# Five attention layers on two streams, then a routed expert mixture

A Trainium2 kernel in raw Bass, and a series of changes to it. Each change is traced through the code, then its result is given.

Two streams of 256 rows pass through five attention layers per round, and the rows written to `x5_dram` then pass through a routed mixture of eight experts. Every engine walks the same `SCHEDULE` list and acts on the tuples that concern it, so one stream's projections, norms and output steps run between the score and mix steps of the other stream. The tensor engine rotates through four `BANK` and four `SLOT` tensors in PSUM and waits for the reader of the previous label before it fills one again. Sync moves the split bf16 parts from the shared buffer `SP` into `QKS[s]`, the shift rows from `MT[s]`, and the context and group loads. Counted semaphores such as `bank_filled`, `act_read`, `dve_read`, `dve_step` and `pool_step` order the engines, and `finish` closes each round.

## The inputs

The reference program's inputs, by name, type and shape:

~~~text
x: float32 [8, 256, 256]
ctx_1024: float32 [8, 256, 256]
fside_BxSxS2_0: float32 [8, 256, 256]
mask_BxS2_bf1: bool [8, 256]
mask_BxSxS2_ik1: int32 [8, 256, 256]
L0_attn_W: float32 [768, 256]
L0_attn_b: float32 [768]
L0_xattn_Wq: float32 [256, 256]
L0_xattn_Wk: float32 [256, 256]
L0_xattn_Wv: float32 [256, 256]
L0_xattn_Wo: float32 [256, 256]
L0_xattn_bo: float32 [256]
L0_xattn_g1: float32 [256]
L0_xattn_b1: float32 [256]
L0_xattn_g2: float32 [256]
L0_xattn_b2: float32 [256]
L0_ffn_n1_w: float32 [256]
L0_ffn_n2_w: float32 [256]
L0_ffn_wq: float32 [256, 256]
L0_ffn_wk: float32 [256, 256]
L0_ffn_wv: float32 [256, 256]
L0_ffn_wo: float32 [256, 256]
L0_ffn_qn_w: float32 [16]
L0_ffn_kn_w: float32 [16]
L0_ffn_gate_w: float32 [4, 256]
L0_ffn_e0_up: float32 [512, 256]
L0_ffn_e0_down: float32 [256, 512]
L0_ffn_e1_w1: float32 [512, 256]
L0_ffn_e1_w2: float32 [512, 256]
L0_ffn_e1_down: float32 [256, 512]
L0_ffn_e2_l1: float32 [512, 256]
L0_ffn_e2_l2: float32 [512, 512]
L0_ffn_e2_l3: float32 [512, 512]
L0_ffn_e2_l4: float32 [256, 512]
L0_ffn_e3_down: float32 [256, 256]
L0_ffn_e3_up: float32 [512, 256]
L0_ffn_e3_out: float32 [256, 512]
L1_attn_ln_w: float32 [256]
L1_attn_ln_b: float32 [256]
L1_attn_Wq: float32 [256, 256]
L1_attn_bq: float32 [256]
L1_attn_Wk: float32 [256, 256]
L1_attn_bk: float32 [256]
L1_attn_Wv: float32 [256, 256]
L1_attn_bv: float32 [256]
L1_attn_Wo: float32 [256, 256]
L1_attn_bo: float32 [256]
L1_xattn_wq_k: float32 [256, 256]
L1_xattn_wq_b: float32 [256]
L1_xattn_wk_k: float32 [256, 256]
L1_xattn_wk_b: float32 [256]
L1_xattn_wv_k: float32 [256, 256]
L1_xattn_wv_b: float32 [256]
L1_xattn_wo_k: float32 [256, 256]
L1_xattn_wo_b: float32 [256]
L1_ffn_wg: float32 [256, 8]
L1_ffn_w1: float32 [8, 256, 1024]
L1_ffn_b1: float32 [8, 1024]
L1_ffn_w2: float32 [8, 1024, 256]
L1_ffn_b2: float32 [8, 256]
~~~

## The kernel

This version passes the check below. Parts that the changes do not touch are left out, as marked.

~~~python
from contextlib import ExitStack
import numpy as np
import concourse.bass as bass
from concourse import mybir
F32 = mybir.dt.float32
BF16 = mybir.dt.bfloat16
I32 = mybir.dt.int32
U32 = mybir.dt.uint32
U8 = mybir.dt.uint8
ALU = mybir.AluOpType
ACT = mybir.ActivationFunctionType
AX = mybir.AxisListType
P = 128
B, S, C = 8, 256, 256
H, D = 16, 16
CC = C // P
TT = S // P
PAIRS = H // 2
LAYERS = 5
STREAMS = 2
HID = 512
E1, DFF, CAP = 8, 1024, int(1.25 * B * S / 8)
KEEP = 192
SKIP = C - KEEP
Q_PARTS = (0, 0, 1, 1, 0, 2)
K_PARTS = (0, 1, 0, 1, 2, 0)
ROWS = 16 * len(Q_PARTS)
SHIFT = 3
LOW = -1.0e30
CAUSAL = (0, 2)
SELF_LN = (1, 2, 3)
class Signal:
    def __init__(self, name, sem, known, step=1):
        self.name, self.sem, self.known, self.step, self.count = name, sem, known, step, 0
    def __call__(self, *label):
        self.count += self.step
        assert self.known["pass"] or not label or (self.name, label) not in self.known, label
        self.known[self.name, label] = self.count
        return self.sem, self.step
    def at(self, *label):
        assert not self.known["pass"] or (self.name, label) in self.known, (self.name, label)
        return self.sem, self.known.get((self.name, label), self.step)
def build(nc, t, known):
    outer = ExitStack()
    with outer:
        x5_dram = nc.dram_tensor("x5_rows", [B * S, C], F32, kind="Internal").ap()
        slots_dram = nc.dram_tensor("slot_rows", [E1 * CAP, C], F32, kind="Internal").ap()
        expert_dram = nc.dram_tensor("expert_rows", [E1 * CAP, C], F32, kind="Internal").ap()
        with ExitStack() as ctx:
            attention_layers(nc, ctx, t, known, x5_dram)
        with ExitStack() as ctx:
            routed_mixture(nc, ctx, t, known, x5_dram, slots_dram, expert_dram)
PARTS, SHIFTED, EXP = PAIRS, PAIRS + 1, PAIRS + 2
def schedule():
    def between(s, l, at=0):
        n = l + 1
        if l == 0:
            steps = [["y"], ["y1"], ["w"], ["k"], ["stat"], ["norm"], [], [], ["T"], ["q"], ["split"]]
        elif l == 1:
            steps = [["y"], ["y1"], ["yT"], ["w"], ["stat"], ["norm"], [], [], ["T"], ["q", "k"], ["again"],
                     ["inverse"], ["spread", "split"]]
        elif l == 2:
            steps = [["y"], ["y1"], ["yT"], ["w"], ["stat"], ["norm"], ["Tf"], [], [], ["gate", "e0", "route"], ["e3a"], ["down"]]
        elif l == 3:
            steps = [["y"], ["y1"], ["yT"], ["w"], ["stat"], ["norm"], [], [], ["T"], ["k", "q"], ["split"]]
        else:
            steps = [["y"], ["y1"], ["yT"], ["w"], ["stat"], ["norm"], [], ["out"]]
        layer = {"T": n, "q": n, "k": n, "v": n, "again": n, "inverse": n, "spread": n, "split": n}
        named = {"y1": ("y", s, l, 1), "Tf": ("T", s, "f", 0)}
        return {at + i: [named.get(x, (x, s, layer.get(x, l), 0)) for x in xs] for i, xs in enumerate(steps)}
    def begin(s, at=0):
        return {at: [("context", s, 0, 0), ("T", s, 0, 0)], at + 1: [("q", s, 0, 0)],
                SHIFTED: [("k", s, 0, 0), ("split", s, 0, 0)]}
    def after_experts(s, places):
        steps = [("stat", s, "f", 0), ("norm", s, "f", 0)] + [(x, s, 3, 0) for x in ("T", "q", "k", "again", "split")]
        return {p: [x] for p, x in zip(places, steps)}
    def attend(s, l, other):
        for p in range(PAIRS):
            yield ("max", s, l, p)
            yield from other.get(p, ())
        yield ("parts", s, l, 0)
        yield from other.get(PARTS, ())
        yield ("v", s, l, 0)
        yield ("shift", s, l, 0)
        yield ("v read", s, l, 0)
        yield from other.get(SHIFTED, ())
        for p in range(PAIRS):
            yield ("exp", s, l, p)
            if p >= 2:
                yield ("mix", s, l, p - 2)
            yield from other.get(EXP + p, ())
        yield ("mix", s, l, PAIRS - 2)
        yield ("mix", s, l, PAIRS - 1)
    def experts(s, other, names):
        places = PLACES[len(names)]
        for n, (name, e) in enumerate(names):
            yield (name, s, 2, e)
            for k in places[n]:
                yield from other.get(k, ())
    FIRST = [("e2a", 0), ("e3b", 0), ("e2b", 0), ("down", 3), ("e2c", 0), ("e1a", 0), ("down", 2), ("e1b", 0),
             ("down", 1)]
    SECOND = [("e0", 0), ("e2a", 0), ("e3a", 0), ("down", 0), ("e2b", 0), ("e3b", 0), ("e2c", 0), ("down", 3),
              ("e1a", 0), ("down", 2), ("e1b", 0), ("down", 1)]
    PLACES = {9: [[0, 1], [2], [3], [4, 5], [6], [9], [], [], []],
              12: [[0], [1], [3], [4], [5], [6, 7], [8], [], [], [], [], []]}
    order = []
    for steps in begin(0).values():
        order += steps
    order += attend(0, 0, begin(1))
    order += attend(1, 0, between(0, 0))
    for l in (1, 2):
        order += attend(0, l, between(1, l - 1))
        order += attend(1, l, between(0, l))
    kept = {k: [x for x in v if x[0] not in ("e0", "e3a", "down")] for k, v in between(1, 2, 0).items()}
    order += experts(0, kept, FIRST)
    order += experts(1, after_experts(0, (0, 1, 3, 4, 5, 6, 7)), SECOND)
    order += attend(0, 3, after_experts(1, (0, 1, 3, 4, 5, PARTS, EXP)))
    order += attend(1, 3, between(0, 3))
    order += attend(0, 4, between(1, 3))
    order += attend(1, 4, between(0, 4))
    for _, steps in sorted(between(1, 4).items()):
        order += steps
    return order
def attention_layers(nc, ctx, t, known, x5_dram):
    def sb(name, shape, dt=F32):
        return ctx.enter_context(nc.sbuf_tensor(name, shape, dt))
    work = []
    def signal(name, step=1):
        sem = ctx.enter_context(nc.semaphore(name))
        work.append(sem)
        return Signal(name, sem, known, step)
# ... lines 132 to 158 left out
    X = [sb(f"x{s}", [P, TT, C]) for s in range(STREAMS)]
    HB = [sb(f"h{s}", [P, TT, C]) for s in range(STREAMS)]
    HT = [sb(f"hT{s}", [P, CC, S]) for s in range(STREAMS)]
    T = [sb(f"t{s}", [P, TT, C]) for s in range(STREAMS)]
    QK = [sb(f"qk{s}", [P, 2, CC, S]) for s in range(STREAMS)]
    SP = sb("split", [P, 6, CC * S], BF16)
    QKS = [sb(f"stack{s}", [ROWS + SHIFT, H // 2, 2, 2, S], BF16) for s in range(STREAMS)]
    V = [sb(f"v{s}", [P, TT, H, 32]) for s in range(STREAMS)]
    GP = [sb(f"gp{s}", [P, TT, S]) for s in range(STREAMS)]
    NQ = [sb(f"nq{s}", [P, TT, S], BF16) for s in range(STREAMS)]
    NK = [sb(f"nk{s}", [P, TT, S], BF16) for s in range(STREAMS)]
    PR = sb("probs", [P, 5, 2, TT, S])
    HIDDEN = [PR[:, k, :, :, :].rearrange("p a b c -> p (a b) c") for k in range(5)]
# ... lines 172 to 175 left out
    ST = [sb(f"st{s}", [P, TT, 6]) for s in range(STREAMS)]
    MV = [sb(f"mv{s}", [P, TT, 2]) for s in range(STREAMS)]
    VE = [sb(f"ve{s}", [P, 2, TT]) for s in range(STREAMS)]
    RSTD = [sb(f"rstd{s}", [P, 2, TT]) for s in range(STREAMS)]
    MX = [sb(f"mx{s}", [P, H, TT]) for s in range(STREAMS)]
    MB = [sb(f"max_parts{s}", [P, TT, 2, SHIFT, H // 2], BF16) for s in range(STREAMS)]
    MT = [sb(f"mT{s}", [SHIFT * H, S], BF16) for s in range(STREAMS)]
    RS = [sb(f"rs{s}", [P, TT, H]) for s in range(STREAMS)]
    NR = [sb(f"nr{s}", [P, TT, 2 * H]) for s in range(STREAMS)]
    NT = [sb(f"nT{s}", [2 * H, S]) for s in range(STREAMS)]
    GT = [sb(f"gt{s}", [P, 10, TT, 4]) for s in range(STREAMS)]
    GM = [sb(f"gmx{s}", [P, 6, TT]) for s in range(STREAMS)]
    SLOT = [ctx.enter_context(nc.psum_tensor(f"slot{i}", [P, TT, S], F32)) for i in range(4)]
    BANK = [ctx.enter_context(nc.psum_tensor(f"bank{i}", [P, 2, S], F32)) for i in range(4)]
# ... lines 190 to 208 left out
    consts_in = ctx.enter_context(nc.semaphore("consts_in"))
    weights_in = [ctx.enter_context(nc.semaphore(f"weights_in{l}")) for l in range(LAYERS + 1)]
    arrived = ctx.enter_context(nc.semaphore("arrived"))
    rounds_ended = ctx.enter_context(nc.semaphore("rounds_ended"))
    released = ctx.enter_context(nc.semaphore("released"))
    COL = {n: i for i, n in enumerate(
        ["g1", "b1", "g2", "b2", "n1", "n2", "lw", "lb", "bqA", "bkA", "bqD", "bkD", "bqE", "bkE", "qn"])}
    GAIN = {1: ("g1", "b1"), 2: ("n1", None), 3: ("lw", "lb"), "f": ("n2", None)}
    QB = {0: "bqA", 3: "bqD", 4: "bqE"}
    KB = {0: "bkA", 3: "bkD", 4: "bkE"}
    def col(name, c=0):
        i = 2 * COL[name] + c
        return cols[:, i:i + 1]
    VROW = {0: 0, 3: 2, 4: 4}
    OROW = {1: 1, 3: 3, 4: 5}
# ... lines 224 to 230 left out
    CONSTS = [(ident, "ident"), (rope_swap, "rope_swap"), (head_sum, "head_sum"), (head_spread, "head_spread"), (rope_cos, "rope_cos"),
              (rope_sin, "rope_sin"), (cols, "cols"), (rows, "rows"), (gate, "gate"), (prefer, "prefer")]
    EXPERTS = [(up0, "up0"), (l1, "l1"), (l2, "l2"), (downs, "downs"), (down3, "down3"), (l3, "l3"), (up3, "up3"),
# ... lines 234 to 251 left out
        def _(pool):
            pool.memset(neg_half[:, :, :], -0.5)
            pool.memset(eps_col[:, :], eps_f)
            pool.memset(sum_cols[:, 0:D], 0.0)
            pool.memset(sum_cols[:, D:32], 1.0)
# ... lines 257 to 269 left out
    ROUNDS = B // STREAMS
    SCHEDULE = schedule()
    def finish(eng, i):
        eng.drain()
        eng.sem_inc(arrived, 1)
        eng.wait_ge(released, i + 1)
    def bank_of(*label):
        return BANK[known.get(("bank", label), 0)]
    def slot_of(*label):
        return SLOT[known.get(("slot", label), 0)]
    def mixing(s, l, p):
        return mixed.at(s, l, p) if p % 2 == 0 else bank_filled.at("o", s, l, p // 2)
    READER = {"T": act_read, "TC": act_read, "q": act_read, "k": act_read, "neg": act_read, "sums": act_read, "inverse": act_read, "q2": dve_read, "k2": dve_read, "o": act_read,
# ... lines 283 to 285 left out
    def reader(label):
        kind, s, l = label[:3]
        if kind == "v":
            return dve_read if l in VROW else act_read
        return READER[kind]
    @block.tensor
    def _(pe):
# ... lines 293 to 295 left out
        def bank(*label):
            at = turns["bank"] % 4
            turns["bank"] += 1
            if last_in_bank[at] is not None:
                pe.wait_ge(*reader(last_in_bank[at]).at(*last_in_bank[at]))
            last_in_bank[at] = label
            known["bank", label] = at
            return BANK[at]
        def slot(phase, *label):
            k = turns["slot"] % len(SLOT)
            turns["slot"] += 1
            if last_in_slot[k] is not None:
                was, lab = last_in_slot[k]
                pe.wait_ge(*(maxed if was == "max" else exped).at(*lab))
            last_in_slot[k] = (phase, label)
            known["slot", (phase, *label)] = k
            return SLOT[k]
        def transposes(label, src):
            ps = bank(*label)
            for c in range(CC):
                for tt in range(TT):
                    mm = pe.transpose(ps[:, c, tt * P:(tt + 1) * P], src[:, tt, c * P:(c + 1) * P], ident[:, :])
            mm.then_inc(*bank_filled(*label))
        def turn(s, l):
            if l == 0:
                pe.wait_ge(*x_in[s].at())
                transposes(("T", s, l), X[s])
                return
            pe.wait_ge(*dve_step.at("h", s, l))
            transposes(("T", s, l), X[s] if l == 4 else HB[s])
        def turn_context(s):
            pe.wait_ge(*dve_step.at("hc", s))
            transposes(("TC", s, 0), HB[s])
        def source(s, l):
            if l == 1:
                pe.wait_ge(*act_read.at("TC", s, 0))
                return GP[s]
            if l == 4:
                pe.wait_ge(*ctx_in[s].at(4))
                return T[s]
            return HT[s]
        def project(kind, s, l, w, src):
            ps = bank(kind, s, l)
            for co in range(CC):
                for ci in range(CC):
                    mm = pe.matmul(ps[:, co, :], proj[:, w, ci, co * P:(co + 1) * P], src[:, ci, :],
                                   start=ci == 0, stop=ci == CC - 1)
            mm.then_inc(*bank_filled(kind, s, l))
        def project_rows(kind, s, l, w, src):
            ps = bank(kind, s, l)
            for tt in range(TT):
                for ci in range(CC):
                    mm = pe.matmul(ps[:, tt, :], src[:, ci, tt * P:(tt + 1) * P], proj[:, w, ci, :],
                                   start=ci == 0, stop=ci == CC - 1)
            mm.then_inc(*bank_filled(kind, s, l))
        def rotary_partners(s, l):
            for n, kind in enumerate(("q", "k")):
                pe.wait_ge(*act_read.at(kind, s, l))
                ps = bank(kind + "2", s, l)
                pe.matmul(ps[:, :, :], rope_swap[:, :], QK[s][:, n, :, :], start=True, stop=True)\
                    .then_inc(*bank_filled(kind + "2", s, l))
# ... lines 357 to 366 left out
        def turn_inverses(s):
            ps = bank("inverse", s, 2)
            pe.wait_ge(*dve_step.at("inverse", s))
            for tt in range(TT):
                mm = pe.transpose(ps[0:2 * H, 0, tt * P:(tt + 1) * P], NR[s][:, tt, :], ident[:, :])
            mm.then_inc(*bank_filled("inverse", s, 2))
        def spread_inverses(s):
            pe.wait_ge(*act_read.at("inverse", s, 2))
            for n, kind in enumerate(("q", "k")):
                ps = bank(kind + "2", s, 2)
                for c in range(CC):
                    mm = pe.matmul(ps[:, c, :], head_spread[:, n * CC + c, :], NT[s][:, :], start=True, stop=True)
                mm.then_inc(*bank_filled(kind + "2", s, 2))
        def scores_for_max(s, l, p):
            if p == 0:
                pe.wait_ge(*stack_in[s].at(l, len(Q_PARTS) - 1))
                if l == 1:
                    pe.wait_ge(*pool_step.at("m_row", s))
            for h in (2 * p, 2 * p + 1):
                ps = slot("max", s, l, h)
# ... lines 387 to 399 left out
        def turn_maxima(s, l):
            ps = bank("neg", s, l)
            out = ps[:, 0, :].bitcast(BF16)
            pe.wait_ge(*dve_step.at("parts", s, l))
            for qt in range(TT):
                mm = pe.transpose(out[0:SHIFT * H, qt * P:(qt + 1) * P],
                                  MB[s][:, qt, :, :, :].rearrange("p a b c -> p (a b c)"), ident_b[:, :])
            mm.then_inc(*bank_filled("neg", s, l))
        def scores_for_exp(s, l, p):
            if p == 0:
                pe.wait_ge(*shift_in[s].at(l, 1))
            for h in (2 * p, 2 * p + 1):
                ps = slot("exp", s, l, h)
                for kt in range(TT):
# ... lines 414 to 420 left out
                    elif l == 4:
                        mm = pe.matmul(ps[:, kt, :], ident_b[:, :], NK[s][:, kt, :], start=False, stop=True)
                mm.then_inc(*slot_filled("exp", s, l, h))
        def mix_values(s, l, p):
            if p == 0:
# ... lines 426 to 429 left out
            if l == 4:
                pe.wait_ge(*dve_step.at("weighted", s, p))
                pe.wait_ge(*pool_step.at("weighted", s, p))
            k = p % 3
            for a in range(2):
# ... lines 435 to 452 left out
        def turn_outputs(s, l, qt):
            if qt == 0:
                pe.wait_ge(*act_read.at("o", s, l, PAIRS // 2 - 1))
            O = QK[s][:, :, :, :].rearrange("p a b c -> p (a b) c")
            ps = bank("y", s, l, qt)
# ... lines 458 to 461 left out
        def expert(kind, s, w, src, kc, halves=2):
            for half in range(halves):
                ps = bank(kind, s, 2, half)
                for j in range(2):
                    o = (2 * half + j) * P
                    for k in range(kc):
                        mm = pe.matmul(ps[:, j, :], w[:, k, o:o + P], src[:, k, :], start=k == 0, stop=k == kc - 1)
                mm.then_inc(*bank_filled(kind, s, 2, half))
        def expert_down(s, e, src):
            ps = bank("down", s, 2, e)
            for tt in range(TT):
                for k in range(4):
                    mm = pe.matmul(ps[:, tt, 0:KEEP], src[:, k, tt * P:(tt + 1) * P], downs[:, e, k, :],
                                   start=k == 0, stop=k == 3)
            mm.then_inc(*bank_filled("down", s, 2, e))
        with pe.Fori(0, ROUNDS) as i:
            for step, s, l, n in SCHEDULE:
# ... lines 479 to 511 left out
                elif step == "w" and l > 0:
                    pe.wait_ge(*act_read.at("yT", s, l))
                    project_rows("w", s, l, wo(l), HT[s])
                elif step == "gate":
# ... lines 516 to 518 left out
                    for tt in range(TT):
                        for ci in range(CC):
                            mm = pe.matmul(ps[:, tt, 0:4], HT[s][:, ci, tt * P:(tt + 1) * P], gate[:, ci, :],
                                           start=ci == 0, stop=ci == CC - 1)
                    mm.then_inc(*bank_filled("gate", s, 2))
                elif step == "e0":
                    expert("e0", s, up0, HT[s], 2)
# ... lines 526 to 535 left out
                elif step == "e3b":
                    pe.wait_ge(*act_read.at("e3a", s, 2, 0))
                    expert("e3b", s, up3, HIDDEN[4], 2)
                elif step == "e1a":
# ... lines 540 to 549 left out
    def _(act):
        free = {k: None for k in range(5)}
        def take(k, reader_is_through):
            if free[k] is not None:
                act.wait_ge(*free[k])
            free[k] = reader_is_through
        def read_turned(kind, s, l, dst, names):
            act.wait_ge(*bank_filled.at(kind, s, l))
            ps = bank_of(kind, s, l)
            if names is None:
                act.activation(dst[:, :, :], ps[:, :, :], ACT.Copy).then_inc(*act_read(kind, s, l))
                return
            gain, bias = names
            for c in range(CC):
                a = act.activation(dst[:, c, :], ps[:, c, :], ACT.Identity, scale=col(gain, c),
                                   bias=col(bias, c) if bias else 0.0)
            a.then_inc(*act_read(kind, s, l))
        def read_projected(kind, s, l):
            n = "qk".index(kind)
            act.wait_ge(*bank_filled.at(kind, s, l))
            if l == 0:
                act.wait_ge(*pool_step.at("nk", s))
            ps = bank_of(kind, s, l)
            scale = 0.25 if kind == "q" and l != 2 else 1.0
            bias = (QB, KB)[n].get(l)
            part = SP[:, 3 * n, :].rearrange("p (c t) -> p c t", c=CC)
            if l == 2:
                act.wait_ge(*pool_step.at("x", s, l))
                act.activation((HB, T)[n][s][:, :, :], ps[:, :, :], ACT.Square).then_inc(*act_step("sq" + kind, s))
            if bias is None:
                if l == 2:
                    scale = col("qn", n)
                else:
                    act.activation(part, ps[:, :, :], ACT.Identity, scale=scale)
                a = act.activation(QK[s][:, n, :, :], ps[:, :, :], ACT.Identity, scale=scale)
            else:
                for c in range(CC):
                    if l != 3:
                        act.activation(part[:, c, :], ps[:, c, :], ACT.Identity, bias=col(bias, c), scale=scale)
                    a = act.activation(QK[s][:, n, c, :], ps[:, c, :], ACT.Identity, bias=col(bias, c), scale=scale)
            a.then_inc(*act_read(kind, s, l))
        def exponentials(s, l, p):
            take(p % 3, mixing(s, l, p))
            for a in range(2):
                h = 2 * p + a
                act.wait_ge(*slot_filled.at("exp", s, l, h))
                ps = slot_of("exp", s, l, h)
                dst = PR[:, p % 3, a, :, :]
# ... lines 598 to 605 left out
        def hidden(kind, s, k, func, through, halves=2):
            take(k, through)
            for half in range(halves):
                act.wait_ge(*bank_filled.at(kind, s, 2, half))
                act.activation(HIDDEN[k][:, 2 * half:2 * half + 2, :], bank_of(kind, s, 2, half)[:, :, :], func)\
                   .then_inc(*act_read(kind, s, 2, half))
        with act.Fori(0, ROUNDS) as i:
            for step, s, l, n in SCHEDULE:
                if step == "T":
                    read_turned("T", s, l, HT[s], GAIN.get(l))
                elif step == "context":
                    read_turned("TC", s, 0, GP[s], ("g2", "b2"))
                elif step in ("q", "k"):
                    read_projected(step, s, l)
                elif step == "v read" and l not in VROW:
                    act.wait_ge(*bank_filled.at("v", s, l))
                    for tt in range(TT):
                        a = act.activation(V[s][:, tt, :, 0:D],
                                           bank_of("v", s, l)[:, tt, :].rearrange("p (h d) -> p h d", d=D), ACT.Copy)
                    a.then_inc(*act_read("v", s, l))
                elif step == "again" and l == 2:
# ... lines 627 to 629 left out
                elif step == "inverse":
                    act.wait_ge(*bank_filled.at("inverse", s, l))
                    act.activation(NT[s][:, :], bank_of("inverse", s, l)[0:2 * H, 0, :], ACT.Copy)\
                       .then_inc(*act_read("inverse", s, l))
                elif step == "shift":
                    act.wait_ge(*bank_filled.at("neg", s, l))
# ... lines 636 to 639 left out
                elif step == "mix" and n % 2 == 1:
                    act.wait_ge(*bank_filled.at("o", s, l, n // 2))
                    O = QK[s][:, :, :, :].rearrange("p a b c -> p (a b) c")
# ... lines 643 to 645 left out
                elif step == "route":
                    act.wait_ge(*dve_step.at("gate_sub", s))
                    act.activation(GT[s][:, 1, :, :], GT[s][:, 0, :, :], ACT.Exp).then_inc(*act_step("gate_exp", s))
                elif step == "e0":
# ... lines 650 to 664 left out
    def _(dve):
        def then(ins):
            ins.then_inc(*dve_chain())
            dve.wait_ge(dve_chain.sem, dve_chain.count)
        def later(ins):
            ins.then_inc(*dve_chain())
            return dve_chain.count
        def read(count):
            dve.wait_ge(dve_chain.sem, count)
        def statistics(s, src, label, mean_square):
            for tt in range(TT):
                a = dve.bn_stats(ST[s][:, tt, :], src[:, tt, :])
            then(a)
            for tt in range(TT):
                a = dve.bn_aggr(MV[s][:, tt, :], ST[s][:, tt, :])
            if mean_square:
                then(a)
                then(dve.tensor_tensor(VE[s][:, 0, :], MV[s][:, :, 0], MV[s][:, :, 0], ALU.mult))
                a = dve.tensor_tensor(MV[s][:, :, 1], VE[s][:, 0, :], MV[s][:, :, 1], ALU.add)
            a.then_inc(*dve_step("stat", *label))
        def centred(s, src, dst, which):
            for tt in range(TT):
                a = dve.tensor_scalar(dst[:, tt, :], src[:, tt, :], MV[s][:, tt, 0:1], RSTD[s][:, which, tt:tt + 1],
                                      ALU.subtract, ALU.mult)
            return a
        def normalise(s, l, after):
            dve.wait_ge(*pool_step.at("rstd", s, l))
            if after in SELF_LN:
                centred(s, T[s], HB[s], 1).then_inc(*dve_step("h", s, after))
            else:
                centred(s, T[s], X[s], 0).then_inc(*dve_step("h", s, after))
        def read_values(s, l):
            dve.wait_ge(*bank_filled.at("v", s, l))
            ps = bank_of("v", s, l)
            dve.wait_ge(*pool_step.at("v_zeros" if l == 4 else "v_ones", s))
            for tt in range(TT):
                a = dve.tensor_tensor(V[s][:, tt, :, 0:D], ps[:, tt, :].rearrange("p (h d) -> p h d", d=D),
                                      rows[:, VROW[l], :].rearrange("p (h d) -> p h d", d=D), ALU.add)
            a.then_inc(*dve_read("v", s, l))
        def partners(s, l):
            for n, kind in enumerate(("q", "k")):
                dve.wait_ge(*bank_filled.at(kind + "2", s, l))
                dve.wait_ge(*pool_step.at("x", s, l))
                sin = rope_sin[:, :].unsqueeze(1).to_broadcast([P, CC, S])
                dve.tensor_tensor((HB, T)[n][s][:, :, :], bank_of(kind + "2", s, l)[:, :, :], sin, ALU.mult)\
                   .then_inc(*dve_read(kind + "2", s, l))
        def rotate(s, l):
            done = []
            for n, kind in enumerate(("q", "k")):
                dve.wait_ge(*dve_read.at(kind + "2", s, l))
                dve.wait_ge(*pool_step.at("cos" + kind, s, l))
                done.append(later(dve.tensor_tensor(QK[s][:, n, :, :], QK[s][:, n, :, :], (HB, T)[n][s][:, :, :],
                                                    ALU.add)))
            return done
        def normalise_heads(s, l):
            for n, kind in enumerate(("q", "k")):
                dve.wait_ge(*bank_filled.at(kind + "2", s, l))
                dve.wait_ge(*act_read.at(kind, s, l))
                dve.tensor_tensor(QK[s][:, n, :, :], QK[s][:, n, :, :], bank_of(kind + "2", s, l)[:, :, :], ALU.mult)\
                   .then_inc(*dve_read(kind + "2", s, l))
        def split(s, l):
            full = [QK[s][:, n, :, :].rearrange("p a b -> p (a b)") for n in range(2)]
            part = [[SP[:, 3 * n + j, :] for j in range(3)] for n in range(2)]
            whole = l in (2, 3)
            done = rotate(s, l) if l == 3 else None
            for n, kind in enumerate("qk"):
# ... lines 731 to 740 left out
                a = dve.tensor_tensor(part[n][2], full[n], part[n][1], ALU.subtract)
            a.then_inc(*dve_step("split", s, l))
        def maximum(s, l, p):
            for h in (2 * p, 2 * p + 1):
# ... lines 745 to 752 left out
        def maxima_parts(s, l):
# ... lines 754 to 758 left out
            then(dve.tensor_tensor(m, m, MB[s][:, :, :, 1, :], ALU.add))
            dve.tensor_scalar(MB[s][:, :, :, 2, :], m, -1.0, None, ALU.mult).then_inc(*dve_step("parts", s, l))
        def outputs(s, l, qt):
            dve.wait_ge(*bank_filled.at("y", s, l, qt))
            ps = bank_of("y", s, l, qt)[:, :, :].rearrange("p a (b e) -> p (a b) e", e=32)
            then(dve.reciprocal(RS[s][:, qt, :].unsqueeze(2), ps[:, :, D:D + 1]))
            dst = HB[s][:, qt, :].rearrange("p (h d) -> p h d", d=D)
            dve.tensor_tensor(dst, ps[:, :, 0:D], RS[s][:, qt, :].unsqueeze(2).to_broadcast([P, H, D]), ALU.mult)\
               .then_inc(*dve_read("y", s, l, qt))
        def residual(s, l):
            t_, x_ = T[s][:, :, :], X[s][:, :, :]
            if l == 0:
                dve.wait_ge(*dve_read.at("y", s, l, TT - 1))
                then(dve.tensor_tensor(t_, x_, HB[s][:, :, :], ALU.add))
                return
            dve.wait_ge(*bank_filled.at("w", s, l))
            ps = bank_of("w", s, l)
            if l == 2:
                dve.wait_ge(*pool_step.at("x", s, 2))
                dve.tensor_copy(T[s][:, :, 0:SKIP], X[s][:, :, 0:SKIP])
                dve.tensor_tensor(T[s][:, :, SKIP:C], ps[:, :, SKIP:C], X[s][:, :, SKIP:C], ALU.add)\
                   .then_inc(*dve_read("w", s, l))
            else:
                dve.wait_ge(*pool_step.at("xb", s, l))
                dve.tensor_tensor(t_, ps[:, :, :], x_, ALU.add).then_inc(*dve_read("w", s, l))
            dve.wait_ge(*dve_read.at("w", s, l))
        def routing(s):
            g = lambda k: GT[s][:, k, :, :]
            m = lambda k: GM[s][:, k, :]
            wide = lambda k: GM[s][:, k, :].unsqueeze(2).to_broadcast([P, TT, 4])
            dve.wait_ge(*dve_read.at("gate", s, 2))
            then(dve.tensor_tensor(g(3), g(2), wide(0), ALU.is_equal))
            then(dve.tensor_tensor(g(3), g(3), prefer[:, :, :], ALU.mult))
# ... lines 792 to 810 left out
        def read_gate(s):
            dve.wait_ge(*bank_filled.at("gate", s, 2))
            dve.tensor_scalar(GT[s][:, 2, :, :], bank_of("gate", s, 2)[:, :, 0:4], 3.4028235e38, -3.4028235e38,
                              ALU.min, ALU.max).then_inc(*dve_read("gate", s, 2))
            dve.wait_ge(*dve_read.at("gate", s, 2))
            then(dve.tensor_reduce(GM[s][:, 0, :], GT[s][:, 2, :, :], AX.X, ALU.max))
            dve.tensor_tensor(GT[s][:, 0, :, :], GT[s][:, 2, :, :],
                              GM[s][:, 0, :].unsqueeze(2).to_broadcast([P, TT, 4]), ALU.subtract)\
               .then_inc(*dve_step("gate_sub", s))
        def add_expert(s, e):
            dve.wait_ge(*bank_filled.at("down", s, 2, e))
            ps = bank_of("down", s, 2, e)
            for tt in range(TT):
                acc = T[s][:, tt, SKIP:C]
                a = dve.scalar_tensor_tensor(out=acc, in0=ps[:, tt, 0:KEEP], scalar=GT[s][:, 9, tt, e:e + 1], in1=acc,
                                             op0=ALU.mult, op1=ALU.add)
            a.then_inc(*dve_read("down", s, 2, e))
            dve.wait_ge(*dve_read.at("down", s, 2, e))
        with dve.Fori(0, ROUNDS) as i:
            for step, s, l, n in SCHEDULE:
                if step == "context":
                    dve.wait_ge(*ctx_in[s].at(0))
                    statistics(s, HB[s], (s, "c"), False)
                    dve.wait_ge(*pool_step.at("rstd", s, "c"))
                    centred(s, HB[s], HB[s], 0).then_inc(*dve_step("hc", s))
                elif step == "v read" and l in VROW:
                    read_values(s, l)
                elif step == "again" and l == 2:
                    dve.wait_ge(*act_read.at("sums", s, l))
                    dve.reciprocal(NR[s][:, :, :], NR[s][:, :, :]).then_inc(*dve_step("inverse", s))
                elif step == "spread":
                    normalise_heads(s, l)
# ... lines 843 to 850 left out
                elif step == "exp" and l == 4:
# ... lines 852 to 855 left out
                    elif s == 1:
                        dve.wait_ge(*mixing(0, l, PAIRS - 2 + n))
                    dve.tensor_tensor(PR[:, 3 + n % 2, 0, :, :], PR[:, n % 3, 0, :, :], GP[s][:, :, :], ALU.mult)\
                       .then_inc(*dve_step("weighted", s, n))
                elif step == "y":
                    outputs(s, l, n)
# ... lines 862 to 865 left out
                elif step == "norm" and l == 2:
                    dve.wait_ge(*pool_step.at("rstd", s, 2))
                    for tt in range(TT):
                        a = dve.tensor_scalar(HB[s][:, tt, :], T[s][:, tt, :], RSTD[s][:, 0, tt:tt + 1], None, ALU.mult)
                    a.then_inc(*dve_step("h", s, "f"))
                    dve.wait_ge(*dve_step.at("h", s, "f"))
                    then(dve.tensor_tensor(T[s][:, :, :], T[s][:, :, :], X[s][:, :, :], ALU.add))
                elif step == "norm":
# ... lines 874 to 889 left out
    def _(pool):
        def then(ins):
            ins.then_inc(*pool_chain())
            pool.wait_ge(pool_chain.sem, pool_chain.count)
        def inverse_roots(s, l, eps, again=None):
            pool.wait_ge(*dve_step.at("stat", s, l))
            a = pool.tensor_scalar(VE[s][:, 0, :], MV[s][:, :, 1], eps, None, ALU.add)
            n = 1
            if again is not None:
                a = pool.tensor_scalar(VE[s][:, 1, :], MV[s][:, :, 1], 1.0 + again, eps * again, ALU.mult, ALU.add)
                n = 2
            then(a)
            pool.tensor_tensor(RSTD[s][:, 0:n, :], VE[s][:, 0:n, :], neg_half[:, 0:n, :], ALU.pow)\
                .then_inc(*pool_step("rstd", s, l))
        def centred(s, l, after):
            for tt in range(TT):
                a = pool.tensor_scalar(X[s][:, tt, :], T[s][:, tt, :], MV[s][:, tt, 0:1], RSTD[s][:, 0, tt:tt + 1],
                                       ALU.subtract, ALU.mult)
            a.then_inc(*pool_step("x", s, after))
        with pool.Fori(0, ROUNDS) as i:
            for s in range(STREAMS):
                pool.memset(V[s][:, :, :, D:32], 1.0).then_inc(*pool_step("v_ones", s))
            for step, s, l, n in SCHEDULE:
                if step == "context":
                    inverse_roots(s, "c", eps_n)
                    pool.wait_ge(*mask_in[s].at("all"))
                    for dst, src in ((NQ[s], QK[s][:, 0, :, :]), (NK[s], QK[s][:, 1, :, :])):
                        a = pool.tensor_scalar(dst[:, :, :], src.bitcast(I32), 1.0e9, -1.0e9, ALU.mult, ALU.add)
                    a.then_inc(*pool_step("nk", s))
                    then(pool.tensor_scalar(m_col[s][:, :], m_u8[s][:, :], -LOW, LOW, ALU.mult, ALU.add))
                    pool.tensor_scalar(m_row[s][:, :], mr_u8[s][:, :], -LOW, LOW, ALU.mult, ALU.add)\
                        .then_inc(*pool_step("m_row", s))
                    pool.wait_ge(*pool_step.at("m_row", s))
                elif step == "stat":
                    if l == 2:
                        inverse_roots(s, l, eps_f)
                    else:
                        inverse_roots(s, l, eps_n, {0: eps_n, 1: eps_f, "f": eps_n}.get(l))
                        if l in (0, 1, "f"):
                            pool.wait_ge(*pool_step.at("rstd", s, l))
                            centred(s, l, 3 if l == "f" else l + 1)
                elif step == "q" and l == 4:
                    pool.wait_ge(*mixing(s, 3, PAIRS - 1))
                    pool.memset(V[s][:, :, :, D:32], 0.0).then_inc(*pool_step("v_zeros", s))
                elif step == "again" and l == 3:
                    for k, kind in enumerate(("q", "k")):
                        pool.wait_ge(*bank_filled.at(kind + "2", s, l))
                        qk = QK[s][:, k, :, :]
                        pool.tensor_tensor(qk, qk, rope_cos[:, :].unsqueeze(1).to_broadcast([P, CC, S]), ALU.mult)\
                            .then_inc(*pool_step("cos" + kind, s, l))
                elif step == "exp" and l == 4:
                    pool.wait_ge(*exped.at(s, l, 2 * n + 1))
                    pool.wait_ge(*group_in[s].at())
                    if n >= 2:
                        pool.wait_ge(*mixing(s, l, n - 2))
                    elif s == 1:
                        pool.wait_ge(*mixing(0, l, PAIRS - 2 + n))
                    pool.tensor_tensor(PR[:, 3 + n % 2, 1, :, :], PR[:, n % 3, 1, :, :], GP[s][:, :, :], ALU.mult)\
                        .then_inc(*pool_step("weighted", s, n))
                elif step == "split" and l in OROW:
                    pool.wait_ge(*(dve_step.at("h", s, l) if l == 4 else pool_step.at("x", s, l)))
                    pool.wait_ge(*bank_filled.at("T", s, l))
                    x_ = X[s][:, :, :]
                    if l == 3:
                        then(pool.tensor_tensor(x_, x_, x_, ALU.add))
                    b_ = rows[:, OROW[l], :].unsqueeze(1).to_broadcast([P, TT, C])
                    pool.tensor_tensor(x_, x_, b_, ALU.add).then_inc(*pool_step("xb", s, l))
            finish(pool, i)
    @block.sync
    def _(sp):
        flat = "b p t c -> (b p) t c"
        def stack(s, l):
            sp.wait_ge(*dve_step.at("split", s, l))
            for j, (a, b) in enumerate(zip(Q_PARTS, K_PARTS)):
                sp.dma_start(QKS[s][D * j:D * (j + 1), :, :, :, :], SP[:, a:3 + b + 1:3 + b - a, :])\
                    .then_inc(*stack_in[s](l, j))
        with sp.Fori(0, ROUNDS) as i:
# ... lines 967 to 975 left out
            for step, s, l, n in SCHEDULE:
# ... lines 977 to 981 left out
                    for a in range(2):
                        rows_of = MT[s][a * SHIFT * PAIRS:(a + 1) * SHIFT * PAIRS, :]
                        sp.dma_start(QKS[s][ROWS:ROWS + SHIFT, :, 0, a, :], rows_of).then_inc(*shift_in[s](l, a))
                elif step == "T" and l == 2:
                    sp.wait_ge(*bank_filled.at("v", s, 1))
                    sp.dma_start(GP[s][:, :, :], t["gpT"][at].rearrange(flat)).then_inc(*group_in[s]())
                elif step == "norm" and l == 3:
                    sp.wait_ge(*dve_step.at("h", s, 4))
                    sp.dma_start(T[s][:, :, :], t["ctxT"][at].rearrange(flat)).then_inc(*ctx_in[s](4))
                elif step == "out":
                    sp.wait_ge(*dve_step.at("h", s, LAYERS))
                    rows_out = x5_dram.rearrange("(b t p) c -> b p t c", t=TT, p=P)[at]
                    sp.dma_start(rows_out.rearrange(flat), X[s][:, :, :]).then_inc(*x_out(s))
# ... lines 995 to 1000 left out
def routed_mixture(nc, ctx, t, known, x5_dram, slots_dram, expert_dram):
    def sb(name, shape, dt=F32):
        return ctx.enter_context(nc.sbuf_tensor(name, shape, dt))
    def signal(name, step=1):
        return Signal(name, ctx.enter_context(nc.semaphore(name)), known, step)
    G = B * S // P
    SLOTS = E1 * CAP
    ST = SLOTS // P
    CH = [(0, P), (P, P), (2 * P, CAP - 2 * P)]
    FC = DFF // P
# ... lines 1011 to 1039 left out
    BANK = [ctx.enter_context(nc.psum_tensor(f"pbank{i}", [P, 512], F32)) for i in range(8)]
# ... lines 1041 to 1066 left out
    UPS = [BANK[k] for k in range(2, 5)]
    DOWNS = [BANK[k] for k in range(5, 8)]
# ... lines 1069 to 1075 left out
        def weights(e):
            if e >= 2:
                sp.wait_ge(*pe_down.at(e - 2, 2))
            sp.dma_start(w1[e % 2][:, :, :], t["w1"][e]).then_inc(*w_in[e % 2](e, 1))
            sp.dma_start(w2[e % 2][:, :, :], t["w2"][e]).then_inc(*w_in[e % 2](e, 2))
# ... lines 1081 to 1097 left out
    def logits(pe, g):
        pe.wait_ge(*act_turned.at(g))
        for ci in range(CC):
            mm = pe.matmul(BANK[2][:, g * E1:(g + 1) * E1], xt[:, g % 2, ci, :], wg[:, ci, :],
                           start=ci == 0, stop=ci == CC - 1)
        mm.then_inc(*pe_logits(g))
    @block.tensor
    def _(pe):
# ... lines 1106 to 1118 left out
        pe.matmul(BANK[3][:, 0:P], upto_b[:, :], flat, start=True, stop=True)
        pe.matmul(BANK[4][:, 0:P], ones_b[:, :], flat, start=True, stop=True).then_inc(*pe_counts("all"))
        for n in range(ST // 2):
            pe.wait_ge(*slots_in[(2 * n) // 5].at("in"))
# ... lines 1123 to 1174 left out
    def _(dve):
        def then(ins):
            ins.then_inc(*dve_chain())
            dve.wait_ge(dve_chain.sem, dve_chain.count)
        def wide(k):
            return red[:, k, :].unsqueeze(2).to_broadcast([P, G, E1])
        L = lambda k: lg[:, k, :, :]
        R = lambda k: red[:, k, :]
# ... lines 1183 to 1327 left out
def program(nc, arrays, known):
    t = {}
    for name, v in arrays.items():
        t[name] = nc.dram_tensor(f"in_{name}", v.shape, mybir.dt.from_np(v.dtype), kind="ExternalInput").ap()
    t["out"] = nc.dram_tensor("out_x", [B * S, C], F32, kind="ExternalOutput").ap()
    for name in ("x", "ctx", "ctxT"):
        t[name] = t[name].rearrange("b (t p) c -> b p t c", p=P)
    build(nc, t, known)
    return nc
# ... lines 1337 to 1347 left out
~~~

## The check

Each version is built for the chip and then run in the instruction-level simulator with its race detector on. The run must end, and the outputs must be finite and agree with the reference within bounds. A version can fail by a data race (a PSUM bank conflict among them), a semaphore race, a deadlock, NaN or inf, wrong values, a read of memory that it has not written, or a refusal by the build. The simulator fills memory that was never written with NaN and refuses most reads of bytes that still belong to an earlier tile.

## Change 1, to the kernel above

~~~diff
--- before.py
+++ after.py
@@ -62,7 +62,7 @@
         elif l == 2:
             steps = [["y"], ["y1"], ["yT"], ["w"], ["stat"], ["norm"], ["Tf"], [], [], ["gate", "e0", "route"], ["e3a"], ["down"]]
         elif l == 3:
-            steps = [["y"], ["y1"], ["yT"], ["w"], ["stat"], ["norm"], [], [], ["T"], ["k", "q"], ["split"]]
+            steps = [["y"], ["y1"], ["yT"], ["w"], ["stat"], ["norm"], [], [], [], ["T", "k", "q"], ["split"]]
         else:
             steps = [["y"], ["y1"], ["yT"], ["w"], ["stat"], ["norm"], [], ["out"]]
         layer = {"T": n, "q": n, "k": n, "v": n, "again": n, "inverse": n, "spread": n, "split": n}
@@ -71,18 +71,18 @@
     def begin(s, at=0):
         return {at: [("context", s, 0, 0), ("T", s, 0, 0)], at + 1: [("q", s, 0, 0)],
                 SHIFTED: [("k", s, 0, 0), ("split", s, 0, 0)]}
-    def after_experts(s, places):
-        steps = [("stat", s, "f", 0), ("norm", s, "f", 0)] + [(x, s, 3, 0) for x in ("T", "q", "k", "again", "split")]
-        return {p: [x] for p, x in zip(places, steps)}
+    def after_experts(s, at=0):
+        steps = [[("stat", s, "f", 0)], [("norm", s, "f", 0)], []] + [[(x, s, 3, 0)] for x in
+                                                                      ("T", "q", "k", "again", "split")]
+        return {at + i: xs for i, xs in enumerate(steps)}
     def attend(s, l, other):
         for p in range(PAIRS):
             yield ("max", s, l, p)
             yield from other.get(p, ())
         yield ("parts", s, l, 0)
         yield from other.get(PARTS, ())
+        yield ("shift", s, l, 0)
         yield ("v", s, l, 0)
-        yield ("shift", s, l, 0)
-        yield ("v read", s, l, 0)
         yield from other.get(SHIFTED, ())
         for p in range(PAIRS):
             yield ("exp", s, l, p)
@@ -113,8 +113,8 @@
         order += attend(1, l, between(0, l))
     kept = {k: [x for x in v if x[0] not in ("e0", "e3a", "down")] for k, v in between(1, 2, 0).items()}
     order += experts(0, kept, FIRST)
-    order += experts(1, after_experts(0, (0, 1, 3, 4, 5, 6, 7)), SECOND)
-    order += attend(0, 3, after_experts(1, (0, 1, 3, 4, 5, PARTS, EXP)))
+    order += experts(1, after_experts(0), SECOND)
+    order += attend(0, 3, after_experts(1))
     order += attend(1, 3, between(0, 3))
     order += attend(0, 4, between(1, 3))
     order += attend(1, 4, between(0, 4))
@@ -574,7 +574,7 @@
             bias = (QB, KB)[n].get(l)
             part = SP[:, 3 * n, :].rearrange("p (c t) -> p c t", c=CC)
             if l == 2:
-                act.wait_ge(*pool_step.at("x", s, l))
+                act.wait_ge(*dve_step.at("x", s, l))
                 act.activation((HB, T)[n][s][:, :, :], ps[:, :, :], ACT.Square).then_inc(*act_step("sq" + kind, s))
             if bias is None:
                 if l == 2:
@@ -617,7 +617,7 @@
                     read_turned("TC", s, 0, GP[s], ("g2", "b2"))
                 elif step in ("q", "k"):
                     read_projected(step, s, l)
-                elif step == "v read" and l not in VROW:
+                elif step == "v" and l not in VROW:
                     act.wait_ge(*bank_filled.at("v", s, l))
                     for tt in range(TT):
                         a = act.activation(V[s][:, tt, :, 0:D],
@@ -691,6 +691,7 @@
             dve.wait_ge(*pool_step.at("rstd", s, l))
             if after in SELF_LN:
                 centred(s, T[s], HB[s], 1).then_inc(*dve_step("h", s, after))
+                centred(s, T[s], X[s], 0).then_inc(*dve_step("x", s, after))
             else:
                 centred(s, T[s], X[s], 0).then_inc(*dve_step("h", s, after))
         def read_values(s, l):
@@ -704,7 +705,6 @@
         def partners(s, l):
             for n, kind in enumerate(("q", "k")):
                 dve.wait_ge(*bank_filled.at(kind + "2", s, l))
-                dve.wait_ge(*pool_step.at("x", s, l))
                 sin = rope_sin[:, :].unsqueeze(1).to_broadcast([P, CC, S])
                 dve.tensor_tensor((HB, T)[n][s][:, :, :], bank_of(kind + "2", s, l)[:, :, :], sin, ALU.mult)\
                    .then_inc(*dve_read(kind + "2", s, l))
@@ -774,7 +774,6 @@
             dve.wait_ge(*bank_filled.at("w", s, l))
             ps = bank_of("w", s, l)
             if l == 2:
-                dve.wait_ge(*pool_step.at("x", s, 2))
                 dve.tensor_copy(T[s][:, :, 0:SKIP], X[s][:, :, 0:SKIP])
                 dve.tensor_tensor(T[s][:, :, SKIP:C], ps[:, :, SKIP:C], X[s][:, :, SKIP:C], ALU.add)\
                    .then_inc(*dve_read("w", s, l))
@@ -833,7 +832,7 @@
                     statistics(s, HB[s], (s, "c"), False)
                     dve.wait_ge(*pool_step.at("rstd", s, "c"))
                     centred(s, HB[s], HB[s], 0).then_inc(*dve_step("hc", s))
-                elif step == "v read" and l in VROW:
+                elif step == "v" and l in VROW:
                     read_values(s, l)
                 elif step == "again" and l == 2:
                     dve.wait_ge(*act_read.at("sums", s, l))
@@ -901,11 +900,6 @@
             then(a)
             pool.tensor_tensor(RSTD[s][:, 0:n, :], VE[s][:, 0:n, :], neg_half[:, 0:n, :], ALU.pow)\
                 .then_inc(*pool_step("rstd", s, l))
-        def centred(s, l, after):
-            for tt in range(TT):
-                a = pool.tensor_scalar(X[s][:, tt, :], T[s][:, tt, :], MV[s][:, tt, 0:1], RSTD[s][:, 0, tt:tt + 1],
-                                       ALU.subtract, ALU.mult)
-            a.then_inc(*pool_step("x", s, after))
         with pool.Fori(0, ROUNDS) as i:
             for s in range(STREAMS):
                 pool.memset(V[s][:, :, :, D:32], 1.0).then_inc(*pool_step("v_ones", s))
@@ -925,9 +919,6 @@
                         inverse_roots(s, l, eps_f)
                     else:
                         inverse_roots(s, l, eps_n, {0: eps_n, 1: eps_f, "f": eps_n}.get(l))
-                        if l in (0, 1, "f"):
-                            pool.wait_ge(*pool_step.at("rstd", s, l))
-                            centred(s, l, 3 if l == "f" else l + 1)
                 elif step == "q" and l == 4:
                     pool.wait_ge(*mixing(s, 3, PAIRS - 1))
                     pool.memset(V[s][:, :, :, D:32], 0.0).then_inc(*pool_step("v_zeros", s))
@@ -947,7 +938,7 @@
                     pool.tensor_tensor(PR[:, 3 + n % 2, 1, :, :], PR[:, n % 3, 1, :, :], GP[s][:, :, :], ALU.mult)\
                         .then_inc(*pool_step("weighted", s, n))
                 elif step == "split" and l in OROW:
-                    pool.wait_ge(*(dve_step.at("h", s, l) if l == 4 else pool_step.at("x", s, l)))
+                    pool.wait_ge(*dve_step.at("h" if l == 4 else "x", s, l))
                     pool.wait_ge(*bank_filled.at("T", s, l))
                     x_ = X[s][:, :, :]
                     if l == 3:
~~~

The centring into `X[s]` moves from the pool engine to the vector engine behind `dve_step` "x", `v` is filled and read in one step after `shift`, and several projection steps move. Two things are to be checked: whether `residual` at layer 2 reads `X[s]` only after `normalise` has finished writing it, and whether the new `v` and `shift` order lets every `BANK` reader proceed.

With `after` equal to 2, `normalise` writes `HB[s]`, then `X[s]`, and the second centring raises `dve_step` "x" for `(s, 2)`. At layer 2 `read_projected` stops at `act.wait_ge(*dve_step.at("x", s, l))` and ends with `a.then_inc(*act_read(kind, s, l))`. `normalise_heads`, at place 12 of `between(s, 1)`, stops the vector engine at `dve.wait_ge(*act_read.at(kind, s, l))`. `residual` at layer 2 comes later, behind `bank_filled` "w" of `between(s, 2)`. A semaphore path through the scalar engine therefore orders its read of `X[s]`.

`bank` takes `turns["bank"] % 4` and waits for the reader of the label four fills back. The scalar engine reads "neg" at `shift`. The next tuple, `v`, is filled and read at once, through `dve_read` for layers 0, 3 and 4 and `act_read` for 1 and 2. `SHIFTED` adds at most three fills after it. Between an even mix and its odd partner the most is two, from `spread` at place 12, so no fill meets an open "o" bank. Each wait in `bank` names a reader no later in `SCHEDULE`, and no circle forms.

Verdict: it passes the check.

Result: the version passed the check.

## Change 2, on top of change 1

~~~diff
--- before.py
+++ after.py
@@ -55,9 +55,9 @@
     def between(s, l, at=0):
         n = l + 1
         if l == 0:
-            steps = [["y"], ["y1"], ["w"], ["k"], ["stat"], ["norm"], [], [], ["T"], ["q"], ["split"]]
+            steps = [["y"], ["y1"], ["w"], ["k"], ["stat"], ["norm"], [], [], [], ["T", "q"], ["split"]]
         elif l == 1:
-            steps = [["y"], ["y1"], ["yT"], ["w"], ["stat"], ["norm"], [], [], ["T"], ["q", "k"], ["again"],
+            steps = [["y"], ["y1"], ["yT"], ["w"], ["stat"], ["norm"], [], [], [], ["T", "q"], ["k"], ["again"],
                      ["inverse"], ["spread", "split"]]
         elif l == 2:
             steps = [["y"], ["y1"], ["yT"], ["w"], ["stat"], ["norm"], ["Tf"], [], [], ["gate", "e0", "route"], ["e3a"], ["down"]]
@@ -976,7 +976,7 @@
                 elif step == "T" and l == 2:
                     sp.wait_ge(*bank_filled.at("v", s, 1))
                     sp.dma_start(GP[s][:, :, :], t["gpT"][at].rearrange(flat)).then_inc(*group_in[s]())
-                elif step == "norm" and l == 3:
+                elif step == "T" and l == 4:
                     sp.wait_ge(*dve_step.at("h", s, 4))
                     sp.dma_start(T[s][:, :, :], t["ctxT"][at].rearrange(flat)).then_inc(*ctx_in[s](4))
                 elif step == "out":
~~~

In the first two layers' `between`, `T` moves one place later, beside `q`, with layer 2's `k` and later steps following; the `ctxT` load is issued at `T` of layer 4. Two things are to be checked: whether sync reaches the `ctxT` load without needing anything the tensor engine does after waiting on `ctx_in[s]`, and whether `SP` is rewritten only after earlier `stack` DMAs have read it.

Place 9 of `between(s, 3)` lists `T`, `k`, `q` of layer 4 in that order, and `source` stops the tensor engine at `pe.wait_ge(*ctx_in[s].at(4))` for `k`. At `T` sync waits for `dve_step.at("h", s, 4)`, which `norm` raises at place 5. The shift copies that sync issues earlier belong to the `shift` tuple, which `attend` yields before `SHIFTED`. All that sync needs is thus produced by tuples ahead of `k`. The "h" increment also ends the vector engine's reading of `T[s]`, so the load overwrites nothing in use.

`SP` serves both streams. `stack` reads it in six DMAs, and `scores_for_max` at `p == 0` waits for `stack_in[s].at(l, len(Q_PARTS) - 1)`, the count after all six. In `read_projected` the scalar engine writes `SP` only after `bank_filled.at(kind, s, l)`; layer 1's `k` and `q` stand at places 3 and 9, behind the other stream's `max` pair 0. Layer 2's `split`, at place 13, follows `normalise_heads`, whose "q2" and "k2" banks are filled later still. Each rewrite follows the six completed reads.

Verdict: it passes the check.

Result: the version passed the check.

## Change 3, on top of change 2

~~~diff
--- before.py
+++ after.py
@@ -62,7 +62,7 @@
         elif l == 2:
             steps = [["y"], ["y1"], ["yT"], ["w"], ["stat"], ["norm"], ["Tf"], [], [], ["gate", "e0", "route"], ["e3a"], ["down"]]
         elif l == 3:
-            steps = [["y"], ["y1"], ["yT"], ["w"], ["stat"], ["norm"], [], [], [], ["T", "k", "q"], ["split"]]
+            steps = [["y"], ["y1"], ["yT"], ["w"], ["stat"], ["norm"], ["k"], [], [], ["T", "q"], ["split"]]
         else:
             steps = [["y"], ["y1"], ["yT"], ["w"], ["stat"], ["norm"], [], ["out"]]
         layer = {"T": n, "q": n, "k": n, "v": n, "again": n, "inverse": n, "spread": n, "split": n}
@@ -976,7 +976,7 @@
                 elif step == "T" and l == 2:
                     sp.wait_ge(*bank_filled.at("v", s, 1))
                     sp.dma_start(GP[s][:, :, :], t["gpT"][at].rearrange(flat)).then_inc(*group_in[s]())
-                elif step == "T" and l == 4:
+                elif step == "norm" and l == 3:
                     sp.wait_ge(*dve_step.at("h", s, 4))
                     sp.dma_start(T[s][:, :, :], t["ctxT"][at].rearrange(flat)).then_inc(*ctx_in[s](4))
                 elif step == "out":
~~~

Layer 4's `k` projection moves to the place after `norm`, ahead of `T`, and the `ctxT` load is issued at `norm` of layer 3 again. Two things are to be checked: whether the other stream's `stack` DMAs have read `SP` before `read_projected` writes the early `k` there, and whether sync can issue the `ctxT` load into `T[s]` without needing work queued behind `k`.

Layer 4 has a `KB` entry, so `read_projected` takes the bias branch, and `l != 3` makes it write `part`, which for `k` is `SP[:, 3, :]`. Stream 0's `k` stands at place 6 of `attend(1, 3, ...)`. There `scores_for_max` has already waited, at pair 0, for `stack_in[1].at(3, 5)`, the count after six DMAs. Stream 1's `k` stands at place 6 of `attend(0, 4, ...)`, behind the same wait on `stack_in[0].at(4, 5)`. The scalar engine starts only on `bank_filled.at("k", s, 4)`, raised by the tensor engine after that wait. The copies have read `SP` by then.

Sync meets `norm` of layer 3 at place 5, one place ahead of `k`, and waits for `dve_step.at("h", s, 4)`. The vector engine raises it at the same tuple, needing `stat` at place 4 and `max` pairs 0 to 5, all queued ahead of `k`. No `shift` tuple of the running attention comes before it in sync's stream. The load is therefore issued without `k`, after the last vector read of `T[s]`, and the wait of `source` on `ctx_in[s]` ends.

Verdict: it passes the check.

Result: the version passed the check.

## Change 4, on top of change 2

~~~diff
--- before.py
+++ after.py
@@ -62,7 +62,7 @@
         elif l == 2:
             steps = [["y"], ["y1"], ["yT"], ["w"], ["stat"], ["norm"], ["Tf"], [], [], ["gate", "e0", "route"], ["e3a"], ["down"]]
         elif l == 3:
-            steps = [["y"], ["y1"], ["yT"], ["w"], ["stat"], ["norm"], [], [], [], ["T", "k", "q"], ["split"]]
+            steps = [["y"], ["y1"], ["yT"], ["w"], ["stat"], ["norm"], ["k"], [], [], ["T", "q"], ["split"]]
         else:
             steps = [["y"], ["y1"], ["yT"], ["w"], ["stat"], ["norm"], [], ["out"]]
         layer = {"T": n, "q": n, "k": n, "v": n, "again": n, "inverse": n, "spread": n, "split": n}
~~~

Layer 4's `k` projection moves to the place after `norm`, three places ahead of `T`, while the `ctxT` load stays at `T`. Two things are to be checked: whether the `SP` halves that `read_projected` writes for `k` are no longer being read by `stack` DMAs, and whether sync can reach the load that raises `ctx_in[s]` without needing tensor-engine work queued behind `k`.

Layer 4's `k` writes `SP[:, 3, :]`. At place 6 of `attend(1, 3, ...)` the tensor engine has already passed `stack_in[1].at(3, 5)` at pair 0, and the scalar engine waits for `bank_filled.at("k", 0, 4)`. The six `stack` DMAs have finished, so this place holds.

After `max` pair 6 the tensor engine enters `k` of stream 0, and `source` waits for `ctx_in[0].at(4)`. Sync issues that load at `T`, place 9, and `attend` yields `shift` of (1, 3) before it. The shift copies read `MT[1]`, which comes from bank "neg". The DMA page of the Trainium skill states that DMA engines do not wait on semaphores; the issuing sequencer does. Sync itself is therefore held at `shift`.

Bank "neg" is filled by `turn_maxima` after `dve_step.at("parts", 1, 3)`. The vector engine reaches `parts` only after `max` pair 7, but 14 of 16 heads have been filled, and heads 14 and 15 are queued behind `k`. The scalar engine also stands at `k`, ahead of `shift`. Tensor waits for sync, sync for scalar and vector, and these for tensor: a deadlock.

Verdict: it deadlocks.

Result: the version deadlocked.

~~~text
DeadlockException: Deadlock detected!
simulate(): machine quiescent with 26 timeline(s) still parked — deadlock:
  core 0 I-2191: parked on SemWait { wait: SyncWait { sync_type: semaphore, id: 116, ant_name: Some("ctx_in0"), wait_mode: sem_ge_imm, wait_value: Some(32), wait_reg: None }, receive_overhead_ns: 12 }
  core 0 I-3590: parked on SemWait { wait: SyncWait { sync_type: semaphore, id: 100, ant_name: Some("bank_filled"), wait_mode: sem_ge_imm, wait_value: Some(147), wait_reg: None }, receive_overhead_ns: 8 }
  core 0 I-3591: parked on DeviceAcquire { device: Engine { engine: Activation, component: WAIT_STAGE }, role: OTHER, parts: DeviceParts { mask: 65535, mode: 0 } }
  core 0 I-3592: parked on DeviceAcquire { device: Engine { engine: Activation, component: WAIT_STAGE }, role: OTHER, parts: DeviceParts { mask: 65535, mode: 0 } }
[cut]
~~~

## Change 5, on top of change 2

~~~diff
--- before.py
+++ after.py
@@ -51,18 +51,19 @@
         with ExitStack() as ctx:
             routed_mixture(nc, ctx, t, known, x5_dram, slots_dram, expert_dram)
 PARTS, SHIFTED, EXP = PAIRS, PAIRS + 1, PAIRS + 2
+OVER = 3
 def schedule():
-    def between(s, l, at=0):
+    def between(s, l, at=OVER):
         n = l + 1
         if l == 0:
-            steps = [["y"], ["y1"], ["w"], ["k"], ["stat"], ["norm"], [], [], [], ["T", "q"], ["split"]]
+            steps = [["y"], ["y1"], ["w"], ["k"], ["stat"], ["norm"], [], ["T"], ["q"], ["v"], ["split"]]
         elif l == 1:
-            steps = [["y"], ["y1"], ["yT"], ["w"], ["stat"], ["norm"], [], [], [], ["T", "q"], ["k"], ["again"],
-                     ["inverse"], ["spread", "split"]]
+            steps = [["y"], ["y1"], ["yT"], ["w"], ["stat"], ["norm"], [], ["T"], ["q", "k"], ["again"], ["inverse", "v"],
+                     ["spread", "split"]]
         elif l == 2:
-            steps = [["y"], ["y1"], ["yT"], ["w"], ["stat"], ["norm"], ["Tf"], [], [], ["gate", "e0", "route"], ["e3a"], ["down"]]
+            steps = [["y"], ["y1"], ["yT"], ["w"], ["stat"], ["norm"], ["Tf", "gate"], ["e0", "route"], ["e3a"], ["down"]]
         elif l == 3:
-            steps = [["y"], ["y1"], ["yT"], ["w"], ["stat"], ["norm"], [], [], [], ["T", "k", "q"], ["split"]]
+            steps = [["y"], ["y1"], ["yT"], ["w"], ["stat"], ["norm"], [], ["T"], ["k", "q"], ["v"], ["split"]]
         else:
             steps = [["y"], ["y1"], ["yT"], ["w"], ["stat"], ["norm"], [], ["out"]]
         layer = {"T": n, "q": n, "k": n, "v": n, "again": n, "inverse": n, "spread": n, "split": n}
@@ -70,27 +71,33 @@
         return {at + i: [named.get(x, (x, s, layer.get(x, l), 0)) for x in xs] for i, xs in enumerate(steps)}
     def begin(s, at=0):
         return {at: [("context", s, 0, 0), ("T", s, 0, 0)], at + 1: [("q", s, 0, 0)],
-                SHIFTED: [("k", s, 0, 0), ("split", s, 0, 0)]}
+                PARTS: [("k", s, 0, 0)], SHIFTED: [("v", s, 0, 0), ("split", s, 0, 0)]}
     def after_experts(s, at=0):
         steps = [[("stat", s, "f", 0)], [("norm", s, "f", 0)], []] + [[(x, s, 3, 0)] for x in
-                                                                      ("T", "q", "k", "again", "split")]
+                                                                      ("T", "q", "k", "v", "again", "split")]
         return {at + i: xs for i, xs in enumerate(steps)}
-    def attend(s, l, other):
+    def attend(s, l, other, before=None, last=True):
         for p in range(PAIRS):
             yield ("max", s, l, p)
+            if before and p < OVER:
+                yield ("exp", *before, PAIRS - OVER + p)
+                yield ("mix", *before, PAIRS - OVER + p - 2)
+                if p == OVER - 1:
+                    yield ("mix", *before, PAIRS - 2)
+                    yield ("mix", *before, PAIRS - 1)
             yield from other.get(p, ())
         yield ("parts", s, l, 0)
         yield from other.get(PARTS, ())
         yield ("shift", s, l, 0)
-        yield ("v", s, l, 0)
         yield from other.get(SHIFTED, ())
-        for p in range(PAIRS):
+        for p in range(PAIRS if last else PAIRS - OVER):
             yield ("exp", s, l, p)
             if p >= 2:
                 yield ("mix", s, l, p - 2)
             yield from other.get(EXP + p, ())
-        yield ("mix", s, l, PAIRS - 2)
-        yield ("mix", s, l, PAIRS - 1)
+        if last:
+            yield ("mix", s, l, PAIRS - 2)
+            yield ("mix", s, l, PAIRS - 1)
     def experts(s, other, names):
         places = PLACES[len(names)]
         for n, (name, e) in enumerate(names):
@@ -101,23 +108,23 @@
              ("down", 1)]
     SECOND = [("e0", 0), ("e2a", 0), ("e3a", 0), ("down", 0), ("e2b", 0), ("e3b", 0), ("e2c", 0), ("down", 3),
               ("e1a", 0), ("down", 2), ("e1b", 0), ("down", 1)]
-    PLACES = {9: [[0, 1], [2], [3], [4, 5], [6], [9], [], [], []],
+    PLACES = {9: [[0, 1], [2], [3], [4, 5], [6, 7], [], [], [], []],
               12: [[0], [1], [3], [4], [5], [6, 7], [8], [], [], [], [], []]}
     order = []
     for steps in begin(0).values():
         order += steps
-    order += attend(0, 0, begin(1))
-    order += attend(1, 0, between(0, 0))
+    order += attend(0, 0, begin(1), last=False)
+    order += attend(1, 0, between(0, 0), before=(0, 0), last=False)
     for l in (1, 2):
-        order += attend(0, l, between(1, l - 1))
-        order += attend(1, l, between(0, l))
+        order += attend(0, l, between(1, l - 1), before=(1, l - 1), last=False)
+        order += attend(1, l, between(0, l), before=(0, l), last=l == 2)
     kept = {k: [x for x in v if x[0] not in ("e0", "e3a", "down")] for k, v in between(1, 2, 0).items()}
     order += experts(0, kept, FIRST)
     order += experts(1, after_experts(0), SECOND)
-    order += attend(0, 3, after_experts(1))
-    order += attend(1, 3, between(0, 3))
-    order += attend(0, 4, between(1, 3))
-    order += attend(1, 4, between(0, 4))
+    order += attend(0, 3, after_experts(1), last=False)
+    order += attend(1, 3, between(0, 3), before=(0, 3), last=False)
+    order += attend(0, 4, between(1, 3), before=(1, 3), last=False)
+    order += attend(1, 4, between(0, 4), before=(0, 4))
     for _, steps in sorted(between(1, 4).items()):
         order += steps
     return order
~~~

Each attention's last three `exp` pairs and their mixes move among the next attention's `max` steps where the two adjoin, `between` starts `OVER` places later, and `v` joins the projection steps. Two things are to be checked: whether `V[s]` is rewritten only after the previous layer's last `mix` has read it, and whether `BANK` rotation never returns to an "o" bank between its two mixes.

`attend` now issues pairs 5, 6 and 7 of `before` after `max` pairs 0, 1 and 2, so mix 7 is queued at `p == OVER - 1`. The next layer's `v` stands at place 12 or 13 of that same attention. After the experts, it follows `attend(1, 2, ...)`, which completes both streams' mixes. The fill of `v` is thus behind mix 7 in the tensor queue, and the TensorE page of the Trainium skill states that matmuls complete in program order. Both writers of `V[s]` first wait for `bank_filled.at("v", s, l)`, so mix 7 has finished reading. The pool's zeroing waits for `mixing(s, 3, PAIRS - 1)` itself.

`turns["bank"] % 4` returns to a bank on the fourth fill after it. Mixes 0 and 1 enclose place 12, with one label at most: "v", "sums" or "down". Mixes 2 and 3 enclose place 14, where `spread` fills "q2" and "k2"; the `max` step that follows uses `SLOT`. Mixes 4 and 5 enclose an empty place, since lists paired with `before` start at 3 and, where `last` is true, end by place 12. Mixes 6 and 7 adjoin. Two fills at most intervene, where three would fit.

Verdict: it passes the check.

Result: the version passed the check.
